# A change to a kernel

A Trainium2 kernel in raw Bass. Each change is traced through the code before it is run; then its result is given, and at the end why.

## The inputs

From the reference program:

~~~python
kernel_name = 'mk_prb_d1_jaxref_r4_b30741'
_drawn_inputs = setup_inputs
def setup_inputs(seed: int=0):
    np.random.seed(seed)
    _w = jnp.asarray
    def _L0_attn_setup():
        import jax, jax.numpy as jnp
        import numpy as np
        import math
        D_MODEL = 256
        NUM_HEADS = 16
        def alibi_slopes(num_heads):
            x = (2 ** 8) ** (1.0 / num_heads)
            return jnp.array([1.0 / x ** (i + 1) for i in range(num_heads)], dtype=jnp.float32)
        key = jax.random.key(seed)
        k1, k2 = jax.random.split(key)
        x = jax.random.normal(k1, (4, 512, D_MODEL), dtype=jnp.float32)
        W_kqv = jax.random.normal(k2, (3 * D_MODEL, D_MODEL), dtype=jnp.float32) * (1.0 / math.sqrt(D_MODEL))
        return {'x': x, 'W_kqv': W_kqv}
    _L0_attn_in = _L0_attn_setup()
    def _L0_ffn_setup():
        import jax, jax.numpy as jnp
        import numpy as np
        B, S, D = (1, 512, 256)
        E, K, F = (8, 2, 352)
        NS = 2
        SCALE = 2.5
        def _swiglu_mlp(x, wg, wu, wd):
            return jax.nn.silu(x @ wg) * (x @ wu) @ wd
        key = jax.random.key(seed)
        ks = jax.random.split(key, 8)
        s = 0.02
        return {'hidden_states': jax.random.normal(ks[0], (B, S, D), jnp.float32), 'gate_w': jax.random.normal(ks[1], (E, D), jnp.float32) * s, 'w_gate': jax.random.normal(ks[2], (E, D, F), jnp.float32) * s, 'w_up': jax.random.normal(ks[3], (E, D, F), jnp.float32) * s, 'w_down': jax.random.normal(ks[4], (E, F, D), jnp.float32) * s, 'sw_gate': jax.random.normal(ks[5], (D, F * NS), jnp.float32) * s, 'sw_up': jax.random.normal(ks[6], (D, F * NS), jnp.float32) * s, 'sw_down': jax.random.normal(ks[7], (F * NS, D), jnp.float32) * s}
    _L0_ffn_in = _L0_ffn_setup()
    _d = {'L0_attn_x': _L0_attn_in['x'], 'L0_attn_W_kqv': _L0_attn_in['W_kqv'], 'L0_ffn_gate_w': _L0_ffn_in['gate_w'], 'L0_ffn_w_gate': _L0_ffn_in['w_gate'], 'L0_ffn_w_up': _L0_ffn_in['w_up'], 'L0_ffn_w_down': _L0_ffn_in['w_down'], 'L0_ffn_sw_gate': _L0_ffn_in['sw_gate'], 'L0_ffn_sw_up': _L0_ffn_in['sw_up'], 'L0_ffn_sw_down': _L0_ffn_in['sw_down']}
    _x0 = _d['L0_attn_x']
    _d['L0_attn_x'] = jax.random.normal(jax.random.fold_in(jax.random.key(seed), 1), (8, 1024, 256), dtype=_x0.dtype)
    del _x0
    return _d
def setup_inputs(seed=0):
    import zlib
    import numpy as np
    out = dict(_drawn_inputs(seed))
    spreads = {}
    factors = {}
    for name, (base, spread) in spreads.items():
        noise = np.random.default_rng([zlib.crc32(name.encode()), seed]).standard_normal(out[name].shape)
        drawn = base * np.exp(spread * noise) if base else spread * noise
        out[name] = jnp.asarray(drawn.astype(out[name].dtype))
    for name, factor in factors.items():
        out[name] = (out[name] * factor).astype(out[name].dtype)
    return out
~~~

## The kernel

This version passes the check below. Parts that the changes do not touch are left out, as marked.

~~~python
from contextlib import ExitStack
import numpy as np
import concourse.bass as bass
from concourse import mybir
F32 = mybir.dt.float32
F32R = mybir.dt.float32r
I32 = mybir.dt.int32
ALU = mybir.AluOpType
ACT = mybir.ActivationFunctionType
AX = mybir.AxisListType
ds = bass.ds
P = 128
B, S, D = 8, 1024, 256
T = B * S
H, HD = 16, 16
E, F = 8, 352
# ... lines 17 to 20 left out
NBLK = T // P
TT = 512
TB = TT // P
# ... lines 24 to 29 left out
GROUPS = B * H // 4
GH = 4
HQ = S // 2
NK = S // P
QR = 4 * HD
S1_ROWS = QR + 2
S2_ROWS = QR + 3
def hold(eng, sem, value, passed):
    eng.wait_ge(sem, value).then_inc(passed, 1)
class Chain:
    def __init__(self, eng, sem, base=0, passed=None):
        self.eng, self.sem, self.base, self.passed, self.k = eng, sem, base, passed, 0
    def link(self, ins):
        ins.then_inc(self.sem, 1)
        self.k += 1
        if self.passed is None:
            self.eng.wait_ge(self.sem, self.base + self.k)
        else:
            hold(self.eng, self.sem, self.base + self.k, self.passed)
# ... lines 49 to 57 left out
def build(nc, x, wqkv, gate_wt, w_gate, w_up, w_down, sw_gate, sw_up, sw_down, ident_in, tri_in, ali, out):
    with ExitStack() as kernel_ctx:
        def dram(name, shape, dt=F32):
            return nc.dram_tensor(name, shape, dt, kind="Internal").ap()
        scratch = dict(
# ... lines 63 to 66 left out
            ali=dram("ali_scratch", [H + 1, 2, S]),
            credit=dram("credit_scratch", [2, P, 1]),
            base=dram("base_scratch", [T, D]),
            yr=dram("yr_scratch", [MOE_TILES * P, D]),
        )
        def sb(name, shape, dt=F32):
            return kernel_ctx.enter_context(nc.sbuf_tensor(name, shape, dt))
# ... lines 74 to 83 left out
            def sb(name, shape, dt=F32):
                return early_ctx.enter_context(nc.sbuf_tensor(name, shape, dt))
# ... lines 86 to 115 left out
def stage(nc, ctx, keep):
    def sb(name, shape, dt=F32):
        return ctx.enter_context(nc.sbuf_tensor(name, shape, dt))
    def ps(name, shape, dt=F32):
        return ctx.enter_context(nc.psum_tensor(name, shape, dt))
    def sem(name):
        return keep["ctx"].enter_context(nc.semaphore(name))
    return sb, ps, sem
def project(nc, keep, scratch, x, wqkv, gate_wt, sw_gate, sw_up, sw_down, ident_in, tri_in, ali):
    with ExitStack() as ctx:
        sb, ps, sem = stage(nc, ctx, keep)
# ... lines 127 to 139 left out
        ve, root, newt, half = sb("ve", [P, TB]), sb("root", [P, TB]), sb("newt", [P, TB]), sb("half", [P, TB])
        lt, cmp_a, cmp_b, pos = (sb(n, [P, NBLK, E]) for n in ("lt", "cmp_a", "cmp_b", "pos"))
        top, chosen = sb("top", [P, NBLK]), sb("chosen", [P, 2, NBLK, E])
        both, carry, run = (sb(n, [P, E, NBLK]) for n in ("both", "carry", "run"))
        region = sb("region", [P, E])
        zeros = cmp_a[:].rearrange("p n e -> p (n e)").bitcast(I32)
        p_xt = ps("p_xt", [P, KD, TT])
        p_qk = [ps(f"p_qk{i}", [P, TT]) for i in range(2)]
        p_v = ps("p_v", [P, TB, D])
        p_g = ps("p_g", [P, TT])
        names = ("w_in ali_st const_in iota_done x_in0 x_in1 ve_ready pow_ready xn_ready xt_ps xt_hi_ok xt_lo_ok "
                 "qk_ps qk_hi_ok qk_lo_ok v_ps v_ok g_ps g_read m_ready cnt_ps "
                 "passed xn_st0 xn_st1 qk_st0 qk_st1 v_st0 v_st1 zero_st dve_ln dve_sel dve_pro pool_pro "
# ... lines 153 to 156 left out
        def _(sp):
            sp.dma_start(w32[:], wqkv.rearrange("(k p) n -> p k n", p=P)).then_inc(s["w_in"], 16)
            sp.dma_start(g32[:], gate_wt.rearrange("(k p) e -> p k e", p=P)).then_inc(s["w_in"], 16)
            sp.dma_start(ident[:], ident_in).then_inc(s["const_in"], 16)
            sp.dma_start(tri[:], tri_in).then_inc(s["const_in"], 16)
            sp.dma_start(scratch["ali"], ali).then_inc(s["ali_st"], 16)
            for i in range(2):
                sp.sem_inc(s[f"qk_st{i}"], 16)
                sp.sem_inc(s[f"v_st{i}"], 16)
            vr = scratch["v"].rearrange("(n b p) d -> n p b d", p=P, b=TB)
            def load_shared(i):
                cols = slice(i * F, (i + 1) * F)
                load_expert(sp, keep, sw_gate[:, cols], sw_up[:, cols], sw_down[cols], s["sw_in"])
            def tile(n, u, turn, first, last):
                pick_n = (lambda a, m: a[m]) if isinstance(n, int) else (
                    lambda a, m: a[ds(m, 1)].rearrange("o p b d -> p (o b) d"))
                if first:
                    load_shared(0)
                sp.wait_ge(s["qk_lo_ok"], 4 * n + 4)
                for hl in range(2):
                    sp.dma_start(scratch["qk"][hl].rearrange("(c p) t -> p c t", p=P)[:, :, ds(n * TT, TT)],
                                 qk_out[u][:, hl].bitcast(F32)).then_inc(s[f"qk_st{u}"], 16)
                sp.wait_ge(s["v_ok"], n + 1)
                sp.dma_start(pick_n(vr, n), v_out[u][:]).then_inc(s[f"v_st{u}"], 16)
            steps(sp, NT, 2, tile, apart=2)
            sp.wait_ge(s["split"], 6)
            load_shared(1)
            for i in range(2):
                sp.wait_ge(s[f"xn_st{i}"], 16 * (NT // 2))
                sp.wait_ge(s[f"qk_st{i}"], 32 * (NT // 2) + 16)
                sp.wait_ge(s[f"v_st{i}"], 16 * (NT // 2 + 1))
            sp.wait_ge(s["ali_st"], 16)
            sp.wait_ge(s["zero_st"], 16)
        @block.gpsimd
        def _(pool):
# ... lines 192 to 197 left out
            def store(n, u):
                hold(pool, s["xn_ready"], n + 1, s["passed"])
# ... lines 200 to 203 left out
            g.memset(half[:], -0.5).then_inc(s["iota_done"], 1)
            g.iota(em8[:], [[1, E]], base=-E, channel_multiplier=0,
                   allow_small_or_imprecise_dtypes=True).then_inc(s["iota_done"], 1)
            g.iota(region[:], [[T, E]], base=0, channel_multiplier=0,
                   allow_small_or_imprecise_dtypes=True).then_inc(s["iota_done"], 1)
            g.iota(keep["token"][:], [[P, NBLK]], base=0, channel_multiplier=1).then_inc(s["iota_done"], 1)
# ... lines 210 to 213 left out
            def power(n):
                hold(pool, s["ve_ready"], n + 1, s["passed"])
                g.tensor_tensor(root[:], ve[:], half[:], ALU.pow).then_inc(s["pow_ready"], 1)
# ... lines 217 to 220 left out
            def tile(n, u, turn, first, last):
# ... lines 222 to 231 left out
        def _(dve):
            v = nc.vector
            pro = Chain(dve, s["dve_pro"])
# ... lines 235 to 243 left out
            def moments(n, u, turn):
                c = Chain(dve, s["dve_ln"], n * LN_LINKS, s["passed"])
# ... lines 246 to 252 left out
                v.tensor_scalar(ve[:], mv[:, :, 1], EPS, None, ALU.add).then_inc(s["ve_ready"], 1)
                return c
            def normalise(c, n, u, turn):
                dve.wait_ge(s["pow_ready"], n + 1)
                c.link(v.tensor_tensor(newt[:], root[:], root[:], ALU.mult))
                c.link(v.tensor_tensor(newt[:], newt[:], ve[:], ALU.mult))
                c.link(v.tensor_scalar(newt[:], newt[:], -0.5, 1.5, ALU.mult, ALU.add))
                c.link(v.tensor_tensor(newt[:], newt[:], root[:], ALU.mult))
                if not (isinstance(n, int) and n < 2):
                    dve.wait_ge(s[f"xn_st{u}"], 16 * turn)
                for b in range(TB):
                    last = v.tensor_scalar(xn[u][:, b], x_sb[u][:, b], mv[:, b, 0:1], newt[:, b:b + 1],
                                           ALU.subtract, ALU.mult)
                last.then_inc(s["xn_ready"], 1)
                assert c.k == LN_LINKS
# ... lines 268 to 273 left out
            def tile(n, u, turn, first, last):
# ... lines 275 to 277 left out
                for chunk in range(4):
# ... lines 279 to 284 left out
                    v.scalar_tensor_tensor(qk_out[u][:, 1, chunk], p_qk[chunk % 2][:], 1.0 if chunk < 2 else 1 / 16,
                                           qk_out[u][:, 0, chunk].bitcast(F32), ALU.mult,
# ... lines 287 to 291 left out
            c = Chain(dve, s["dve_sel"])
# ... lines 293 to 297 left out
            def pick_top(src, k):
                c.link(v.tensor_reduce(top[:], src, AX.X, ALU.max))
                c.link(v.tensor_tensor(cmp_a[:], src, wide(top), ALU.is_equal))
                c.link(v.tensor_tensor(cmp_b[:], cmp_a[:], em, ALU.mult))
                c.link(v.tensor_reduce(pick[:, k], cmp_b[:], AX.X, ALU.min))
                c.link(v.tensor_tensor(chosen[:, k], em, wide(pick[:, k]), ALU.is_equal))
            pick_top(lg, 0)
            c.link(v.scalar_tensor_tensor(lt[:], chosen[:, 0], -1e30, lg, ALU.mult, ALU.add))
            pick_top(lt[:], 1)
            v.tensor_tensor(both[:].rearrange("p e n -> p n e"), chosen[:, 0], chosen[:, 1],
                            ALU.add).then_inc(s["m_ready"], 1)
# ... lines 309 to 312 left out
            c.link(v.tensor_tensor_scan(flat, carry[:].rearrange("p e n -> p (e n)"), total, 0.0, ALU.mult, ALU.add))
            v.tensor_copy(count[:], run[:, :, NBLK - 1])
            c.link(v.tensor_tensor(both[:].rearrange("p e n -> p (e n)"), flat, total, ALU.subtract))
            c.link(v.tensor_tensor(pos[:], before, both[:].rearrange("p e n -> p n e"), ALU.add))
            c.link(v.tensor_tensor(pos[:], pos[:], region[:, None, :].to_broadcast([P, NBLK, E]), ALU.add))
            for k in range(2):
                c.link(v.tensor_tensor(cmp_b[:], pos[:], chosen[:, k], ALU.mult))
                c.link(v.tensor_reduce(slot[:, k], cmp_b[:], AX.X, ALU.add))
            v.tensor_copy(keep["slot_i"][:], slot[:])
        @block.scalar
        def _(act):
            a = nc.scalar
            def split_x(n, u):
                act.wait_ge(s["xt_ps"], n + 1)
                a.copy(xt_hi[u][:], p_xt[:]).then_inc(s["xt_hi_ok"], 1)
            split_x(0, 0)
            def tile(n, u, turn, first, last):
# ... lines 330 to 337 left out
                a.copy(v_out[u][:], p_v[:]).then_inc(s["v_ok"], 1)
            steps(act, NT, 2, tile)
        @block.tensor
        def _(pe):
# ... lines 342 to 359 left out
            def tile(n, u, turn, first, last):
                pe.wait_ge(s["xt_lo_ok"], n + 1)
                xs = lambda b: [lambda k, w=w: w[u][:, k, b * P:(b + 1) * P] for w in (xt_hi, xt_lo)]
                if not first:
                    pe.wait_ge(s["g_read"], n)
                for b in range(TB):
                    ins = products(p_g[:, b * E:(b + 1) * E], xs(b), [lambda k, w=w: w[:, k] for w in (g_hi, g_lo)])
                ins.then_inc(s["g_ps"], 1)
                for c in range(4):
                    if c == 2 and not last:
                        turn_x(n + 1, 1 - u)
                    if not (first and c < 2):
# ... lines 372 to 374 left out
                if not first:
                    pe.wait_ge(s["v_ok"], n)
                for b in range(TB):
                    ins = products(p_v[:, b], xs(b), [lambda k, w=w: w[:, k, 2 * D:3 * D] for w in (w_hi, w_lo)])
                ins.then_inc(s["v_ps"], 1)
# ... lines 380 to 384 left out
def experts(nc, keep, scratch, x, w_gate, w_up, w_down):
    with ExitStack() as ctx:
        sb, ps, sem = stage(nc, ctx, keep)
# ... lines 388 to 402 left out
        base, end, one8 = sb("base", [P, E]), sb("end", [P, E]), sb("one8", [P, E])
# ... lines 404 to 406 left out
        p_x = ps("pe_x", [P, KD, P])
        p_gate, p_up = ps("p_gate", [P, 512]), ps("p_up", [P, 512])
        p_h, p_y = ps("pe_h", [P, 3, P]), ps("pe_y", [P, 512])
        names = ("passed w_in split tab tiles_ready pool_pro copied scat")
# ... lines 411 to 417 left out
        def io(eng, q, n, src, dst, ids_of=None, residual=None):
# ... lines 419 to 426 left out
            for i in range(XB):
                eng.sem_inc(q[f"y_st{i}"], 16)
# ... lines 429 to 436 left out
            def step(j, u, turn, first, last):
# ... lines 438 to 440 left out
                else:
                    load(j + XB - 1, (u + XB - 1) % XB, None if first else j)
                if not first:
# ... lines 444 to 449 left out
            steps(eng, n, XB, step, apart=XB - 1)
# ... lines 451 to 454 left out
        def _(pool):
            g = nc.gpsimd
            g.memset(one8[:], 1.0).then_inc(s["pool_pro"], 1)
            g.iota(tile_no, [[1, MOE_TILES]], base=0, channel_multiplier=0,
                   allow_small_or_imprecise_dtypes=True).then_inc(s["pool_pro"], 1)
            with pool.Fori(0, NT) as n:
                g.tensor_copy(slot_c[:], keep["slot_i"][:, :, ds(n * TB, TB)]).then_inc(s["copied"], 1)
                g.tensor_copy(token_c[:], keep["token"][:, ds(n * TB, TB)]).then_inc(s["copied"], 1)
                hold(pool, s["copied"], 2 * n + 2, s["passed"])
# ... lines 464 to 468 left out
                hold(pool, s["scat"], n * (16 * 2 * TB) + 16 * 2 * TB, s["passed"])
# ... lines 470 to 473 left out
            def step(j, u, turn, first, last):
                hold(pool, rt[f"id_in{u}"], 16 * (turn + 1), s["passed"])
                g.indirect_dma_start(x_sb[u][:], None, scratch["xn"],
                                     bass.IndirectOffsetOnAxis(ids[u][:], 0)).then_inc(rt[f"x_in{u}"], 16)
            steps(pool, MOE_TILES, XB, step)
        def pe_stream(pe, q, n, subs, gu, dn, gu_off, dn_off):
# ... lines 480 to 486 left out
            def project_up(j, u, off, up):
                i = 0
                for k in range(KD):
                    for a, b in ((0, 0), (0, 1), (1, 0)):
                        ins = t.matmul((p_gate, p_up)[up][:, 0:F], xt[a][u % 2][:, k],
# ... lines 492 to 494 left out
                ins.then_inc(q["up_ps" if up else "gate_ps"], 1)
            def turn_h(job):
                pe.wait_ge(q["h_ok"], job + 1)
                for c, rows in enumerate(FC):
                    ins = t.transpose(p_h[0:rows, c], h_sb[:, c * P:c * P + rows], ident[:])
                ins.then_inc(q["ht_ps"], 1)
# ... lines 501 to 512 left out
            def step(j, u, turn, first, last):
                if first:
                    turn_x(0, 0, 0)
                for sub in range(subs):
# ... lines 517 to 521 left out
                    if not (first and sub == 0):
# ... lines 523 to 529 left out
            steps(pe, n, XB, step, lead=2)
# ... lines 531 to 538 left out
        def act_stream(act, q, n, subs):
            a = nc.scalar
            def split_x(j, par):
                act.wait_ge(q["xt_ps"], j + 1)
                a.copy(xt[0][par][:], p_x[:]).then_inc(q["xt_hi"], 1)
            def step(j, u, turn, first, last):
                par = u % 2
                if first:
                    split_x(0, 0)
                for sub in range(subs):
# ... lines 549 to 555 left out
                    a.copy(ht[0][jp][:, 0:2], p_h[:, 0:2])
                    a.copy(ht[0][jp][0:FC[2], 2], p_h[0:FC[2], 2]).then_inc(q["ht_hi"], 1)
            steps(act, n, XB, step)
        def dve_stream(dve, q, n, subs):
# ... lines 560 to 563 left out
            def finish(j, u, turn):
                dve.wait_ge(q["y_ps"], j + 1)
                if subs == NS:
                    dve.wait_ge(q[f"r_in{u}"], 16 * (turn + 1))
                    v.tensor_tensor(y_sb[u][:], p_y[:, 0:D], y_sb[u][:], ALU.add).then_inc(q["y_free"], 1)
# ... lines 569 to 571 left out
            dve.sem_inc(q["y_free"], 1)
            def step(j, u, turn, first, last):
                par = u % 2
                if first:
                    split_x(0, 0)
                for sub in range(subs):
# ... lines 578 to 582 left out
                    v.tensor_tensor(h_sb[:], p_up[:, 0:F], gated[:], ALU.mult).then_inc(q["h_ok"], 1)
                    if sub == 0 and not first:
# ... lines 585 to 588 left out
                    v.tensor_tensor(ht[1][jp][0:FC[2], 2], p_h[0:FC[2], 2], ht[0][jp][0:FC[2], 2].bitcast(F32),
                                    ALU.subtract).then_inc(q["ht_lo"], 1)
                if last:
                    finish(j, u, turn)
            steps(dve, n, XB, step)
        @block.sync
        def _(sp):
            io(sp, sh, NBLK, scratch["xn"], scratch["base"], None, x)
            sp.wait_ge(s["tiles_ready"], 1)
            sp.wait_ge(s["scat"], 16 * 2 * NBLK)
            io(sp, rt, MOE_TILES, scratch["lists"], scratch["yr"], blk_i)
        @block.vector
        def _(dve):
            v = nc.vector
            c = Chain(dve, s["tab"])
            dve.wait_ge(s["pool_pro"], 2)
            c.link(v.tensor_scalar(nt_f[:], count[:], float(P - 1), None, ALU.add))
            c.link(v.tensor_copy(nt_i[:], nt_f[:]))
            c.link(v.tensor_scalar(nt_i[:], nt_i[:], 7, None, ALU.arith_shift_right))
            c.link(v.tensor_copy(nt_f[:], nt_i[:]))
            c.link(v.tensor_tensor_scan(end[:], one8[:], nt_f[:], 0.0, ALU.mult, ALU.add))
            c.link(v.tensor_tensor(base[:], end[:], nt_f[:], ALU.subtract))
            c.link(v.tensor_scalar(t_exp, tile_no, end[0:1, 0:1], None, ALU.is_ge))
            for e in range(1, E - 1):
                c.link(v.scalar_tensor_tensor(t_exp, tile_no, end[0:1, e:e + 1], t_exp, ALU.is_ge, ALU.add))
            c.link(v.tensor_copy(t_blk[:], tile_no))
            for e in range(E):
                c.link(v.tensor_scalar(adj[:, e:e + 1], base[:, e:e + 1], -1.0, float(e * T // P), ALU.mult, ALU.add))
                c.link(v.tensor_scalar(t_cmp, t_exp, float(e), adj[0:1, e:e + 1], ALU.is_equal, ALU.mult))
                c.link(v.tensor_tensor(t_blk[:], t_blk[:], t_cmp, ALU.add))
            c.link(v.tensor_scalar(blk_i[:], t_blk[:], float(E * T // P - 1), None, ALU.min))
            c.link(v.tensor_scalar(w_off_i[:, 0], t_exp, float(GU), None, ALU.mult))
            c.link(v.tensor_scalar(w_off_i[:, 1], t_exp, float(DN), None, ALU.mult))
            c.link(v.tensor_copy(yslot, keep_slot[:]))
            for e in range(E):
                c.link(v.tensor_scalar(base[:, e:e + 1], adj[:, e:e + 1], float(-P), None, ALU.mult))
                for k in range(2):
                    c.link(v.tensor_scalar(keep_slot[:, k], pick[:, k], float(e - E), base[:, e:e + 1],
                                           ALU.is_equal, ALU.mult))
                    c.link(v.tensor_tensor(yslot[:, k], yslot[:, k], keep_slot[:, k], ALU.add))
            v.tensor_copy(keep_slot[:], yslot).then_inc(s["tiles_ready"], 1)
            dve_stream(dve, sh, NBLK, NS)
            dve_stream(dve, rt, MOE_TILES, 1)
        @block.scalar
        def _(act):
            act_stream(act, sh, NBLK, NS)
            act_stream(act, rt, MOE_TILES, 1)
        @block.tensor
        def _(pe):
            pe_stream(pe, sh, NBLK, NS, keep["shared_gu"], keep["shared_dn"],
                      lambda pe, j, sub: sub * GU, lambda pe, j, sub: sub * DN)
            pe.wait_ge(s["split"], 6 * E)
            pe.wait_ge(s["tiles_ready"], 1)
            def offset(row, most):
                return lambda pe, j, sub: pe.value_load(w_off_i[0:1, row, ds(j, 1)], min_val=0, max_val=most)
            pe_stream(pe, rt, MOE_TILES, 1, wgu, wdn, offset(0, (E - 1) * GU), offset(1, (E - 1) * DN))
def attend(nc, keep, scratch, out):
    with ExitStack() as ctx:
        sb, ps, sem = stage(nc, ctx, keep)
        ident, logits, pick, slot, em8 = (keep[k] for k in ("ident", "logits", "pick", "slot", "em8"))
        NB_OP = 3
        k_op = [sb(f"k_op{i}", [S2_ROWS, GH, S], F32R) for i in range(NB_OP)]
        q_op = [sb(f"q_op{i}", [96, GH, S], F32R) for i in range(NB_OP)]
# ... lines 652 to 658 stand in the diff
        rec = sb("rec", [P, 4, GH])
        att = sb("att", [P, 2 * NK, D])
        base_c = [sb(f"base_c{i}", [P, D]) for i in range(2)]
        y_c = [[sb(f"y_c{k}{i}", [P, D]) for i in range(2)] for k in range(2)]
        fin = sb("fin", [P, 3, NK, D])
        slot_i = sb("yslot_i", [P, 2, NBLK], I32)
        col_i = [sb(f"col_i{i}", [P, 2], I32) for i in range(2)]
        col_w = [sb(f"col_w{i}", [P, 2]) for i in range(2)]
        wts = sb("wts", [P, 2, NBLK])
# ... lines 668 to 677 stand in the diff
        k_in = [sem(f"t_k_in{u}") for u in range(NB_OP)]
        v_in_s = [sem(f"t_v_in{u}") for u in range(NB_OP)]
# ... lines 680 to 703 stand in the diff
            emit(0, 0, 0, False, True)
            with eng.Fori(0, turns) as i:
                for r in range(3):
                    emit(i * 3 + (1 + r), (1 + r) % 3, i + (1 + r) // 3, True, True)
            emit(GROUPS - 1, (GROUPS - 1) % 3, (GROUPS - 1) // 3, True, False)
        def following(u, turn):
            return (u + 1) % 3, turn + (1 if u == 2 else 0)
        block = ctx.enter_context(nc.Block())
# ... lines 712 to 718 stand in the diff
            def load(g, u):
                b, hg = g // (H // GH), g % (H // GH)
                for base, op, parts in ((0, k_op, (0, 1, 0, 1)), (D, q_op, (0, 0, 1, 1))):
                    for r, hl in enumerate(parts):
                        sp.dma_start(op[u][r * HD:(r + 1) * HD].bitcast(F32),
                                     qk[hl][ds(hg * (GH * HD) + base, GH * HD), ds(b * S, S)]
                                     .rearrange("(h d) t -> d h t", d=HD)).then_inc(k_in[u], 16)
                sp.dma_start(k_op[u][QR:QR + 2].bitcast(F32),
                             ali[ds(hg * GH, GH)].rearrange("h a t -> a h t")).then_inc(k_in[u], 16)
                sp.dma_start(v_in[u][:], scratch["v"][ds(b * S, S), ds(hg * (GH * HD), GH * HD)]
                             .rearrange("(k p) c -> p k c", p=P)).then_inc(v_in_s[u], 16)
            def send_max(g, u):
                for c in range(CHUNKS):
                    half, h = divmod(c, GH)
                    sp.wait_ge(s["m_ok"], g * CHUNKS + (c + 1))
                    sp.dma_start(q_op[u][QR + 2:QR + 3, h, half * HQ:(half + 1) * HQ]
                                 .rearrange("o (q c) -> o q c", q=4).bitcast(F32),
# ... lines 736 to 741 stand in the diff
                    if has_prev:
                        sp.wait_ge(s["pv_done"], g * (2 * NK) + NK)
                    load((g + 2) % GROUPS, (u + 2) % 3)
                if has_next:
                    send_max(g + 1, following(u, turn)[0])
            groups(sp, group)
            for i in range(NB_OP):
                n_loads = len([g for g in range(GROUPS + 1) if g % 3 == i])
                sp.wait_ge(k_in[i], n_loads * 16 * 9)
                sp.wait_ge(v_in_s[i], n_loads * 16)
            for half in range(2):
                sp.wait_ge(s["fin_ok"], half + 1)
                ring = (B - 1) % 2 * NK + 4 * half
                rows = ((B - 1) * NK + 4 * half) * P
                sp.dma_start(out[rows:rows + 4 * P].rearrange("(q p) d -> p q d", p=P),
                             att[:, ring:ring + 4]).then_inc(s["fin_st"], 16)
            sp.wait_ge(s["fin_st"], 32)
        @block.gpsimd
        def _(pool):
# ... lines 761 to 769 stand in the diff
            for i in range(2):
                pool.dma_start(scratch["credit"][i], wts[:, 0, 0:1]).then_inc(s[f"o_st{i}"], 16)
            CPB = 7
            def combine(n, u, turn, ring):
                c = Chain(pool, s["pool_c"], n * CPB + 1, s["passed"])
                pool.dma_start(base_c[u][:], scratch["base"][ds(n * P, P)]).then_inc(s[f"base_in{u}"], 16)
                c.link(g_.tensor_copy(col_w[u][:], wts[:, :, ds(n, 1)].rearrange("p a o -> p (a o)")))
                c.link(g_.tensor_copy(col_i[u][:], slot_i[:, :, ds(n, 1)].rearrange("p a o -> p (a o)")))
                for k in range(2):
                    g_.indirect_dma_start(y_c[k][u][:], None, scratch["yr"],
                                          bass.IndirectOffsetOnAxis(col_i[u][:, k:k + 1], 0)).then_inc(s[f"yg_in{u}"], 16)
                hold(pool, s[f"base_in{u}"], 16 * (turn + 1), s["passed"])
                hold(pool, s[f"o_st{u}"], 16 * (turn + 1), s["passed"])
                acc = base_c[u]
                c.link(g_.tensor_tensor(acc[:], acc[:], att[:, ds(ring, 1)].rearrange("p o d -> p (o d)"), ALU.add))
                hold(pool, s[f"yg_in{u}"], 32 * (turn + 1), s["passed"])
                for k in range(2):
                    y = y_c[k][u]
                    c.link(g_.tensor_scalar(y[:], y[:], col_w[u][:, k:k + 1], None, ALU.mult))
                    c.link(g_.tensor_tensor(acc[:], acc[:], y[:], ALU.add))
                assert c.k == CPB
                pool.sem_inc(s["c_ok"], 1)
                pool.dma_start(out[ds(n * P, P)], acc[:]).then_inc(s[f"o_st{u}"], 16)
            GB = H // GH
            with pool.Fori(0, B - 1) as b:
                hold(pool, s["att_ok"], b * (GB * 2) + GB * 2, s["passed"])
                with pool.Fori(0, NK // 2) as i:
                    for u in range(2):
                        combine(b * NK + i * 2 + u, u, b * (NK // 2) + i, (b % 2) * NK + i * 2 + u)
            first = (B - 1) * NK
            pool.dma_start(fin[:, 0], scratch["base"][first * P:].rearrange("(q p) d -> p q d", p=P)).then_inc(s["fin_base"], 16)
            for q in range(NK):
                for k in range(2):
                    g_.indirect_dma_start(fin[:, 1 + k, q], None, scratch["yr"],
                                          bass.IndirectOffsetOnAxis(slot_i[:, k, first + q:first + q + 1], 0)
                                          ).then_inc(s["fin_y"], 16)
            for i in range(2):
                pool.wait_ge(s[f"o_st{i}"], 16 * ((B - 1) * NK // 2 + 1))
        @block.vector
        def _(dve):
            v = nc.vector
            c = Chain(dve, s["dve_w"])
            lg = logits[:].rearrange("p (n e) -> p n e", e=E)
            wide = lambda a: a[:, :, None].to_broadcast([P, NBLK, E])
            c.link(v.tensor_reduce(t64[:], lg, AX.X, ALU.max))
            v.tensor_tensor(ex[:], lg, wide(t64), ALU.subtract).then_inc(s["sub_ok"], 1)
            def weights():
                dve.wait_ge(s["ex_ok"], 1)
                c.link(v.tensor_reduce(z64[:], ex[:], AX.X, ALU.add))
                c.link(v.reciprocal(t64[:], z64[:]))
                c.link(v.tensor_tensor(ex[:], ex[:], wide(t64), ALU.mult))
                em = em8[:, None, :].to_broadcast([P, NBLK, E])
                for k in range(2):
                    c.link(v.tensor_tensor(cmp_[:], em, wide(pick[:, k]), ALU.is_equal))
                    c.link(v.tensor_tensor(cmp_[:], cmp_[:], ex[:], ALU.mult))
                    c.link(v.tensor_reduce(wts[:, k], cmp_[:], AX.X, ALU.add))
                c.link(v.tensor_tensor(t64[:], wts[:, 0], wts[:, 1], ALU.add))
                c.link(v.tensor_scalar(t64[:], t64[:], 1e-20, None, ALU.add))
                c.link(v.reciprocal(z64[:], t64[:]))
                for k in range(2):
# ... lines 830 to 849 stand in the diff
                dst = att[:, ds((b % 2) * NK + 4 * half, 4), ds(hg * (GH * HD), GH * HD)]
                v.tensor_tensor(dst.rearrange("p q (h c) -> p q h c", h=GH), ot[:, :, :, 0:HD],
# ... lines 852 to 887 stand in the diff
                    final(1)
            groups(dve, group)
        @block.scalar
        def _(act):
            a = nc.scalar
# ... lines 893 to 899 stand in the diff
                if c >= 4 or not (isinstance(g, int) and g == 0):
                    act.wait_ge(m_in[c % 4], g * 32 + 16 * (c // 4))
                a.copy(m_row[c % 4][:], p2[bank][0:4, 0:P]).then_inc(s["s2_read"], 1)
                act.wait_ge(s["s2_read"], use + 4)
                act.sem_inc(s["m_ok"], 1)
            def spread_v(g, u, turn):
                act.wait_ge(v_in_s[u], 16 * (turn + 1))
# ... lines 907 to 914 stand in the diff
            def group(g, u, turn, has_prev, has_next):
                base, r = ring2(g), 0
                nu, nt = following(u, turn)
                for n in range(UNITS):
                    half, kb, h = n // HALF, n % HALF // GH, n % GH
                    act.wait_ge(s["s2_ps"], base + (r + 1))
                    if h == 0:
                        act.wait_ge(s["pv_done"], g * (2 * NK) + (half * NK + kb - 3 + NK))
                    a.activation(probs[kb % 4][:, h], p2[bank2(r)][:], ACT.Exp).then_inc(s["s2_read"], 1)
                    r += 1
                    if n in TURN_AT and has_next:
                        row_copy(g + 1, base + r, bank2(r), TURN_AT[n])
                        r += 1
                    if n % HALF == OUT_COPY and (n >= HALF or has_prev):
                        output_copy(*((g, 0) if n >= HALF else (g - 1, 1)))
                    if n == V_SPREAD and has_next:
                        spread_v(g + 1, nu, nt)
                if not has_next:
                    output_copy(g, 1)
            groups(act, group)
        @block.tensor
        def _(pe):
            t = nc.tensor
# ... lines 938 to 949 stand in the diff
                half, kb, h = n // HALF, n % HALF // GH, n % GH
                pe.wait_ge(s["s2_read"], use + 1)
                if kb == 0:
                    pe.wait_ge(m_in[h], g * 32 + 16 * (half + 1))
                t.matmul(p2[bank][:], k_op[u][0:S2_ROWS, h, kb * P:(kb + 1) * P],
                         q_op[u][0:S2_ROWS, h, half * HQ:(half + 1) * HQ], start=True, stop=True).then_inc(s["s2_ps"], 1)
            def products(g, u, half, kb, read):
                pe.wait_ge(s["s2_read"], read)
                if kb == 0:
# ... lines 959 to 985 stand in the diff
                    r2 += 1
                    if has_next:
                        if n == 0:
# ... lines 989 to 997 stand in the diff
                        products(g - 1, (u + 2) % 3, 1, NK - 1, b2 + 2)
                    elif l % GH == 2 and n != 2:
                        kb = l // GH - 1
                        if kb >= 0:
                            products(g, u, half, kb, read[n - 3])
                        else:
                            products(g, u, 0, NK - 1, read[n - 3])
                    if l == OUT_TURN and (half or has_prev):
                        turn_output(*((g, 0) if half else (g - 1, 1)), b1 + r1, bank1(not has_prev, r1))
                        r1 += 1
                if not has_next:
                    products(g, u, 1, NK - 1, read[UNITS - 1])
                    turn_output(g, 1, b1 + r1, bank1(not has_prev, r1))
            groups(pe, group)
def kernel(L0_attn_x, L0_attn_W_kqv, L0_ffn_gate_w, L0_ffn_w_gate, L0_ffn_w_up, L0_ffn_w_down,
           L0_ffn_sw_gate, L0_ffn_sw_up, L0_ffn_sw_down):
    import concourse.bacc as bacc
    from concourse.bass_utils import run_bass_kernel_spmd
    f32 = np.float32
    ratio = (2 ** 8) ** (1.0 / H)
    slopes = np.array([1.0 / ratio ** (i + 1) for i in range(H)], dtype=f32)
    bias = slopes[:, None] * (np.arange(S) - (S - 1)).astype(f32)[None, :]
    top = (bias.view(np.uint32) & np.uint32(0xFFFFF000)).view(f32)
    ali = np.zeros((H + 1, 2, S), f32)
    ali[:H, 0], ali[:H, 1], ali[H] = top, bias - top, 1.0
    arrays = {
        "x": np.ascontiguousarray(L0_attn_x).reshape(T, D),
        "wqkv": np.ascontiguousarray(np.asarray(L0_attn_W_kqv).T),
        "gate_wt": np.ascontiguousarray(np.asarray(L0_ffn_gate_w).T),
        "w_gate": np.ascontiguousarray(L0_ffn_w_gate),
        "w_up": np.ascontiguousarray(L0_ffn_w_up),
        "w_down": np.ascontiguousarray(L0_ffn_w_down),
        "sw_gate": np.ascontiguousarray(L0_ffn_sw_gate),
        "sw_up": np.ascontiguousarray(L0_ffn_sw_up),
        "sw_down": np.ascontiguousarray(L0_ffn_sw_down),
        "ident": np.eye(P, dtype=f32),
        "tri": np.triu(np.ones((P, P), f32), 1),
        "ali": ali,
    }
    nc = bacc.Bacc("TRN2", target_bir_lowering=False, num_devices=1)
    args = [nc.dram_tensor(f"in_{k}", a.shape, mybir.dt.from_np(a.dtype), kind="ExternalInput").ap()
            for k, a in arrays.items()]
    out = nc.dram_tensor("out_0", (T, D), F32, kind="ExternalOutput").ap()
    build(nc, *args, out)
    r = run_bass_kernel_spmd(nc, [{f"in_{k}": a for k, a in arrays.items()}], core_ids=[0])
    return r.results[0]["out_0"].reshape(B, S, D)
~~~

## The check

Each version is built for the chip and then run in the instruction-level simulator with its race detector on. The run must end, and the outputs must be finite and agree with the reference within bounds. A version can fail by a data race, a semaphore race, a deadlock, NaN or inf, wrong values, a read of memory that it has not written, or a refusal by the build. The simulator fills memory that was never written with NaN and refuses most reads of bytes that still belong to an earlier tile.

## Change 1, to the kernel above

~~~diff
--- before.py
+++ after.py
@@ -652,7 +652,6 @@
         v_in = [sb(f"v_in{i}", [P, NK, GH * HD]) for i in range(NB_OP)]
         v_op = [sb(f"v_op{i}", [P, NK, GH, 32]) for i in range(NB_OP)]
         probs = [sb(f"probs{i}", [P, GH, HQ]) for i in range(4)]
-        mx = [sb(f"mx{i}", [P, 4, 2]) for i in range(2)]
         neg = [sb(f"neg{i}", [P, 4], F32R) for i in range(2)]
         m_row = [sb(f"m_row{i}", [4, P], F32R) for i in range(4)]
         o_sb = [sb(f"o_sb{i}", [P, HQ]) for i in range(2)]
@@ -668,10 +667,10 @@
         ex, cmp_ = (fin[:, 0, 2 * i:2 * i + 2].rearrange("p q d -> p (q d)").rearrange("p (n e) -> p n e", e=E)
                     for i in range(2))
         t64, z64 = sb("t64", [P, NBLK]), sb("z64", [P, NBLK])
-        p1 = [ps(f"p1_{i}", [P, 512]) for i in range(3)]
+        p1 = [ps(f"p1_{i}", [P, S]) for i in range(2)]
         p2 = [ps(f"p2_{i}", [P, 512]) for i in range(3)]
-        p_o = [ps(f"p_o{i}", [P, HQ]) for i in range(2)]
-        names = ("passed ones_in init s1_ps s1_read s2_ps s2_read neg_ok m_ok pv_done v_ok o_ok rec_ok att_ok sub_ok "
+        p_o = ps("p_o", [P, HQ])
+        names = ("passed ones_in init init_v s1_ps s1_read s2_ps s2_read m_ok pv_done v_ok o_ok rec_ok att_ok sub_ok "
                  "ex_ok w_ready dve_w pool_c col_ok o_st0 o_st1 c_ok base_in0 base_in1 yg_in0 yg_in1 fin_base fin_y "
                  "dve_f fin_ok fin_st")
         s = {n: sem("t_" + n) for n in names.split()}
@@ -680,24 +679,24 @@
         m_in = [sem(f"t_m_in{c}") for c in range(4)]
         UNITS = 2 * NK * GH
         HALF = UNITS // 2
-        MAX_UNITS = 2 * GH * 4 * 2
-        CHUNK = 8
+        MAX_UNITS = 2 * GH * 4
+        CHUNK = 4
         CHUNKS = MAX_UNITS // CHUNK
         AHEAD = [min(MAX_UNITS, MAX_UNITS * (n + 1) // (UNITS - 3)) for n in range(UNITS)]
-        TURN_AT = {CHUNK * c + 10: c for c in range(CHUNKS - 1)} | {UNITS - 1: CHUNKS - 1}
-        OUT_COPY, OUT_TURN = 6, 12
+        TURN_AT = {2 * CHUNK * c + 10: c for c in range(CHUNKS - 1)} | {UNITS - 1: CHUNKS - 1}
+        OUT_COPY, OUT_TURN = 3, 12
         V_SPREAD = 20
         R1 = MAX_UNITS + 2
         R2 = UNITS + CHUNKS
         def ring1(g, first):
             return MAX_UNITS if first else g * R1 + (MAX_UNITS - 1)
         def bank1(first, r):
-            return ((MAX_UNITS if first else MAX_UNITS - 1) + r) % 3
+            return ((MAX_UNITS if first else MAX_UNITS - 1) + r) % 2
         def ring2(g):
             return g * R2 + CHUNKS
         def bank2(r):
             return (CHUNKS + r) % 3
-        assert R1 % 3 == 0 and R2 % 3 == 0
+        assert R1 % 2 == 0 and R2 % 3 == 0
         def groups(eng, emit):
             turns = (GROUPS - 2) // 3
             assert turns * 3 == GROUPS - 2
@@ -712,7 +711,6 @@
         @block.sync
         def _(sp):
             qk, ali = scratch["qk"], scratch["ali"]
-            sp.wait_ge(s["init"], 2 * NB_OP)
             for i in range(NB_OP):
                 sp.dma_start(k_op[i][QR + 2:QR + 3].bitcast(F32),
                              ali[H:H + 1, 0:1].to_broadcast([1, GH, S])).then_inc(s["ones_in"], 16)
@@ -736,6 +734,7 @@
                                  m_row[c % 4][:].bitcast(F32)).then_inc(m_in[c % 4], 16)
             load(0, 0)
             load(1, 1)
+            sp.wait_ge(s["init"], NB_OP)
             send_max(0, 0)
             def group(g, u, turn, has_prev, has_next):
                 if has_next and not (isinstance(g, int) and g + 2 >= GROUPS):
@@ -761,9 +760,9 @@
             g_ = nc.gpsimd
             for i in range(NB_OP):
                 g_.memset(q_op[i][QR:96].bitcast(F32), 1.0).then_inc(s["init"], 1)
-                pool.wait_ge(s["init"], 2 * i + 1)
-                g_.memset(v_op[i][:], 1.0).then_inc(s["init"], 1)
-                pool.wait_ge(s["init"], 2 * i + 2)
+            pool.wait_ge(s["init"], NB_OP)
+            for i in range(NB_OP):
+                g_.memset(v_op[i][:], 1.0).then_inc(s["init_v"], 1)
             g_.tensor_copy(slot_i[:], slot[:]).then_inc(s["pool_c"], 1)
             pool.wait_ge(s["pool_c"], 1)
             pool.wait_ge(s["w_ready"], 1)
@@ -830,20 +829,16 @@
                     ins = v.scalar_tensor_tensor(wts[:, k], wts[:, k], ROUTE_SCALE, z64[:], ALU.mult, ALU.mult)
                 ins.then_inc(s["w_ready"], 1)
             dve.sem_inc(s["c_ok"], 2 * NK)
-            dve.sem_inc(s["s1_read"], 3)
-            def max_unit(g, use, bank, w):
+            dve.sem_inc(s["s1_read"], 2)
+            def max_unit(use, bank, w):
                 dve.wait_ge(s["s1_ps"], use + 1)
-                r = w % CHUNK
-                m = mx[w // CHUNK % 2]
-                v.tensor_reduce(m[:, r // 2, r % 2:r % 2 + 1], p1[bank][:], AX.X, ALU.max).then_inc(s["s1_read"], 1)
-                if r == CHUNK - 1:
-                    dve.wait_ge(s["s1_read"], use + 4)
-                    v.tensor_reduce(neg[w // CHUNK % 2][:], m[:], AX.X, ALU.max, negate=True).then_inc(s["neg_ok"], 1)
+                v.tensor_reduce(neg[w // CHUNK % 2][:, w % CHUNK:w % CHUNK + 1], p1[bank][:], AX.X, ALU.max,
+                                negate=True).then_inc(s["s1_read"], 1)
             def output(g, half, use, bank):
                 x_no = g * 2 + half
                 b, hg = g // (H // GH), g % (H // GH)
                 dve.wait_ge(s["s1_ps"], use + 1)
-                ot = p1[bank][:].rearrange("p (q h c) -> p q h c", q=4, h=GH)
+                ot = p1[bank][:, 0:512].rearrange("p (q h c) -> p q h c", q=4, h=GH)
                 v.reciprocal(rec[:], ot[:, :, :, HD]).then_inc(s["rec_ok"], 1)
                 dve.wait_ge(s["c_ok"], b * NK + NK)
                 dve.wait_ge(s["rec_ok"], x_no + 1)
@@ -852,36 +847,36 @@
                                 rec[:, :, :, None].to_broadcast([P, 4, GH, HD]), ALU.mult).then_inc(s["att_ok"], 1)
                 dve.wait_ge(s["att_ok"], x_no + 1)
                 dve.sem_inc(s["s1_read"], 1)
-            FIN_LINKS = 3 * 4
-            def final(half):
-                cf = Chain(dve, s["dve_f"], half * FIN_LINKS)
+            def last_terms():
+                cf = Chain(dve, s["dve_f"])
                 dve.wait_ge(s["fin_base"], 16)
                 dve.wait_ge(s["fin_y"], 16 * 2 * NK)
+                for k in range(2):
+                    for q in range(NK):
+                        n = (B - 1) * NK + q
+                        ins = v.scalar_tensor_tensor(fin[:, 0, q], fin[:, 1 + k, q], wts[:, k, n:n + 1],
+                                                     fin[:, 0, q], ALU.mult, ALU.add)
+                    cf.link(ins)
+            def final(half):
                 ring = (B - 1) % 2 * NK + 4 * half
-                for step in range(3):
-                    for q in range(4):
-                        acc = att[:, ring + q]
-                        n = (B - 1) * NK + 4 * half + q
-                        if step == 0:
-                            cf.link(v.tensor_tensor(acc, acc, fin[:, 0, 4 * half + q], ALU.add))
-                        else:
-                            cf.link(v.scalar_tensor_tensor(acc, fin[:, step, 4 * half + q], wts[:, step - 1, n:n + 1],
-                                                           acc, ALU.mult, ALU.add))
-                dve.sem_inc(s["fin_ok"], 1)
+                acc = att[:, ring:ring + 4]
+                v.tensor_tensor(acc, acc, fin[:, 0, 4 * half:4 * half + 4], ALU.add).then_inc(s["fin_ok"], 1)
             for w in range(MAX_UNITS):
-                max_unit(0, w, w % 3, w)
+                max_unit(w, w % 2, w)
             weights()
             def group(g, u, turn, has_prev, has_next):
                 base, r, w = ring1(g, not has_prev), 0, 0
                 for n in range(UNITS):
                     if has_next:
                         while w < AHEAD[n]:
-                            max_unit(g + 1, base + r, bank1(not has_prev, r), w)
+                            max_unit(base + r, bank1(not has_prev, r), w)
                             w, r = w + 1, r + 1
                     if n % HALF == OUT_TURN and (n >= HALF or has_prev):
                         pg, ph = (g, 0) if n >= HALF else (g - 1, 1)
                         output(pg, ph, base + r, bank1(not has_prev, r))
                         r += 1
+                    if n == HALF - 1 and not has_next:
+                        last_terms()
                 if not has_next:
                     final(0)
                     output(g, 1, base + r, bank1(not has_prev, r))
@@ -893,7 +888,7 @@
             act.wait_ge(s["sub_ok"], 1)
             a.activation(ex[:], ex[:], ACT.Exp).then_inc(s["ex_ok"], 1)
             act.sem_inc(s["s2_read"], 3)
-            act.sem_inc(s["o_ok"], 2)
+            act.sem_inc(s["o_ok"], 1)
             act.sem_inc(s["pv_done"], NK)
             def row_copy(g, use, bank, c):
                 act.wait_ge(s["s2_ps"], use + 1)
@@ -907,8 +902,8 @@
                 a.copy(v_op[u][:, :, :, 0:HD], v_in[u][:].rearrange("p k (h d) -> p k h d", h=GH)).then_inc(s["v_ok"], 1)
             def output_copy(g, half):
                 act.wait_ge(s["pv_done"], (g * 2 + half) * NK + 2 * NK)
-                a.copy(o_sb[half][:], p_o[half][:]).then_inc(s["o_ok"], 1)
-            act.wait_ge(s["init"], 2 * NB_OP)
+                a.copy(o_sb[half][:], p_o[:]).then_inc(s["o_ok"], 1)
+            act.wait_ge(s["init_v"], NB_OP)
             spread_v(0, 0, 0)
             for c in range(CHUNKS):
                 row_copy(0, c, c % 3, c)
@@ -938,12 +933,14 @@
             def max_unit(u, use, bank, w):
                 chunk, r = divmod(w, CHUNK)
                 half, h = divmod(chunk, GH)
-                qb, kh = 4 * half + r // 2, r % 2
+                qb = 4 * half + r
                 pe.wait_ge(s["s1_read"], use + 1)
-                t.matmul(p1[bank][:], q_op[u][0:S1_ROWS, h, qb * P:(qb + 1) * P],
-                         k_op[u][0:S1_ROWS, h, kh * 512:(kh + 1) * 512], start=True, stop=True).then_inc(s["s1_ps"], 1)
-            def turn_max(g, use, bank, c):
-                pe.wait_ge(s["neg_ok"], g * CHUNKS + (c + 1))
+                for kh in range(2):
+                    ins = t.matmul(p1[bank][:, kh * 512:(kh + 1) * 512], q_op[u][0:S1_ROWS, h, qb * P:(qb + 1) * P],
+                                   k_op[u][0:S1_ROWS, h, kh * 512:(kh + 1) * 512], start=True, stop=True)
+                ins.then_inc(s["s1_ps"], 1)
+            def turn_max(read, use, bank, c):
+                pe.wait_ge(s["s1_read"], read)
                 pe.wait_ge(s["s2_read"], use + 1)
                 t.transpose(p2[bank][0:4, 0:P], neg[c % 2][:].bitcast(F32), ident[:]).then_inc(s["s2_ps"], 1)
             def score_unit(g, u, use, bank, n):
@@ -959,27 +956,31 @@
                     pe.wait_ge(s["v_ok"], g + 1)
                     pe.wait_ge(s["o_ok"], g * 2 + (half + 1))
                 for h in range(GH):
-                    ins = t.matmul(p_o[half][32 * h:32 * h + 32], v_op[u][:, kb, h], probs[kb % 4][:, h],
+                    ins = t.matmul(p_o[32 * h:32 * h + 32], v_op[u][:, kb, h], probs[kb % 4][:, h],
                                    start=(kb == 0), stop=(kb == NK - 1))
                 ins.then_inc(s["pv_done"], 1)
             def turn_output(g, half, use, bank):
-                pe.wait_ge(s["o_ok"], g * 2 + (half + 3))
+                pe.wait_ge(s["o_ok"], g * 2 + (half + 2))
                 pe.wait_ge(s["s1_read"], use + 1)
                 for q in range(4):
                     ins = t.transpose(p1[bank][:, q * P:(q + 1) * P], o_sb[half][:, q * P:(q + 1) * P], ident[:])
                 ins.then_inc(s["s1_ps"], 1)
             pe.wait_ge(s["ones_in"], 16 * NB_OP)
             pe.wait_ge(k_in[0], 16 * 9)
+            pe.wait_ge(s["init"], 1)
             for w in range(MAX_UNITS):
-                max_unit(0, w, w % 3, w)
-                if w % CHUNK == 2 and w >= CHUNK:
-                    turn_max(0, w // CHUNK - 1, (w // CHUNK - 1) % 3, w // CHUNK - 1)
-            turn_max(0, CHUNKS - 1, (CHUNKS - 1) % 3, CHUNKS - 1)
+                max_unit(0, w, w % 2, w)
+                if w % CHUNK == 1 and w >= CHUNK:
+                    c = w // CHUNK - 1
+                    turn_max(CHUNK * (c + 1) + 2, c, c % 3, c)
+            turn_max(MAX_UNITS + 2, CHUNKS - 1, (CHUNKS - 1) % 3, CHUNKS - 1)
+            pe.wait_ge(s["init"], NB_OP)
             def group(g, u, turn, has_prev, has_next):
                 b1, r1, w = ring1(g, not has_prev), 0, 0
                 b2, r2 = ring2(g), 0
                 nu, nt = following(u, turn)
                 read = {}
+                maxed = {}
                 for n in range(UNITS):
                     score_unit(g, u, b2 + r2, bank2(r2), n)
                     read[n] = b2 + (r2 + 4)
@@ -989,9 +990,10 @@
                             pe.wait_ge(k_in[nu], (nt + 1) * (16 * 9))
                         while w < AHEAD[n]:
                             max_unit(nu, b1 + r1, bank1(not has_prev, r1), w)
+                            maxed[w] = b1 + (r1 + 3)
                             w, r1 = w + 1, r1 + 1
                         if n in TURN_AT:
-                            turn_max(g + 1, b2 + r2, bank2(r2), TURN_AT[n])
+                            turn_max(maxed[CHUNK * (TURN_AT[n] + 1) - 1], b2 + r2, bank2(r2), TURN_AT[n])
                             r2 += 1
                     half, l = divmod(n, HALF)
                     if l == 2 and half == 0 and has_prev:
~~~

### Trace

1. Hunks in order.
 - `mx` goes; `neg`, `m_row`, `o_sb` stay.
 - `p1` becomes two `[P, S]` PSUM tensors, `p_o` becomes one; `init_v` added, `neg_ok` dropped.
 - `MAX_UNITS` 32, `CHUNK` 4, new `TURN_AT` formula, `OUT_COPY` 3, `bank1` modulo 2.
 - SP: the `init` wait moves from before the loads to before `send_max`.
 - Pool: `q_op` memsets count on `init`, `v_op` memsets on `init_v`.
 - DVE: `max_unit` reduces 1024 columns straight into `neg`; `output` reads `[:, 0:512]`; `last_terms` added, `final` shortened.
 - ACT: `o_ok` seed 1, copies from the single `p_o`, waits on `init_v`.
 - PE: two matmuls per unit, `turn_max` waits on `s1_read`, new `o_ok` thresholds, `init` waits, `maxed`.

2. PSUM space and operands. `p1` takes 2 × 4 KiB = 4 banks, `p2` 3, `p_o` 1: exactly 8. Each `p1` matmul writes `kh * 512:(kh + 1) * 512`, one 2 KiB bank, with `start=True`. The Trainium skill (Advanced Engine Details) says that one instruction may read several PSUM banks, so the 1024-column reduce is legal. `neg` was already an F32R output of a negated max. `p_o[32 * h:32 * h + 32]` slices a tensor that is no longer a list. SBUF shrinks.

3. `p1` ring. The seed of `s1_read` is 2 and unit `use` waits for `use + 1`, so it needs `use - 1` reads, meaning unit `use - 2` is read. Use 0 and use 1 pass at once; use 2 needs 3, the first reduce. Group 0 starts at 32, does 32 maxima and one output, and ends at 65. Group 1 starts at `34 + 31` = 65, with `bank1` = 31 % 2 = 1 = 65 % 2. Each middle group uses 34 numbers, which is even, so parity holds. The last group has outputs at n=12, n=44 and after the loop on both engines. At a given n both engines place maxima before the output, so numbering matches.

4. Does PE read `neg` only after four reduces? Unit `use` being read corresponds to 2 + use + 1 = `use + 3`, which is `maxed[w] = b1 + (r1 + 3)`. In the prologue chunk 0 ends at use 3: 6 = `CHUNK * (c + 1) + 2`. The last is 34 = `MAX_UNITS + 2`. The output's `dve.sem_inc(s["s1_read"], 1)` is a sequencer instruction and could run early, but it stands behind `dve.wait_ge(s["att_ok"], x_no + 1)`, whose producer follows the reduces in a FIFO engine. The count is exact.

5. Is `maxed[...]` defined at every turn? `AHEAD[n]` = 32(n+1)//61. At n=10 it is 5 (w 3 exists); n=18 gives 9 against 8; n=34 gives 18 against 16; n=58 gives 30 against 28; n=63 gives 32. No KeyError arises.

6. Can DVE overwrite `neg[c % 2]` while PE transposes it? The removed `neg_ok` never guarded this direction. Chunk c+2 starts at w=4c+8. For c=0 it is issued at n=17, after the turn at n=10; for c=1, n=24 after 18; for c=5, w=28 at n=55 after 50. In the prologue turn c is at w=4c+5, before 4c+8. DVE first waits `s1_ps` from that later matmul, and PE matmuls complete in program order. Across groups, turn 6 at n=58 and turn 7 at n=63 precede w=0 and w=4 of the next group. The transposed read is closed.

7. Column meaning: `qb = 4 * half + r` goes to column r, and both key halves fall into one reduce. This equals the old maximum of two partial maxima. Still eight chunks, so `m_ok`, `m_in`, `m_row` and `R2` = 72 are unchanged.

8. Single `p_o`. Let x = 2g + half. The first product waits for `o_ok` ≥ x+1, and with seed 1 that means x copies: the previous item left `p_o`. `turn_output` waits x+2, its own copy. For x=0: 1 passes, then 2. For x=63: 64, then 65 = 1 + 64 copies. Accumulation groups of four heads lie in different quadrants. `o_sb[half]` is rewritten by copy x+2, whose `pv_done` wait follows `turn_output(x)` in PE order.

9. Can the single buffer deadlock? PE issues the last product of half 1 of g-1 at n=2, then ACT copies after activation 3, then PE needs it at n=6. ACT needs scores 0 to 3 and that product, all ahead of PE's stop. In the middle, the product at n=34 is followed by the copy at ACT n=35 and PE's need at n=38. PE's turn at n=34 needs only DVE reads and earlier `p2` reads. No cycle.

10. Initialisation. The `q_op` memset covers partitions 64 to 95; loads write 0 to 63 of `q_op` and rows 0 to 66 of `k_op`, so early loads touch disjoint bytes. `send_max` writes row 66 of `q_op`, after `init` ≥ 3. PE reads rows 64 and 65 of `q_op[0]` after `init` ≥ 1. Might a later memset supply that 1? Each memset covers the same partitions, each Q7 core goes on only after finishing its share, and completion needs all eight cores, so increments arrive in program order. PE waits for 3 before any group touches `q_op[1]`. `v_op` is whole after `init_v` = 3, before ACT's `spread_v`, and PE reads through `v_ok`.

11. `last_terms` at n=31 of group 31. `fin_base` and `fin_y` come from Pool after it handles batch 6, needing `att_ok` ≥ 56, outputs of groups 0 to 27, which DVE finished. Pool waits on nothing later of DVE, so this ends. The k=0 trip writes eight separate `fin[:, 0, q]`; `cf.link(ins)` waits for the last, FIFO covers the others, then k=1 reads them. The second link precedes `final`. `fin_y` waits the full 256. `wts` has not changed since `weights`.

12. `final(half)` adds base-plus-experts to `att`, whose last writer is waited by `att_ok`. `final(0)` signals on completion, SP then stores four slots while `output(g, 1)` writes the other four. `final(1)` signals 2. Sums are reordered only by rounding. Operands have equal shape `[P, 4, D]` and one start quadrant.

13. Weighing. No fault is established. The riskiest new access is PE's transpose of `neg` without `neg_ok`, closed by `pe.wait_ge(s["s1_read"], read)` with the exact count of step 4; next is the partial wait `init` ≥ 1, closed by Pool's per-core order. The forecast is a pass, with residual doubt about how the detector sees that partial wait.

Verdict before the run: it passes the check (chance of passing: 85 in 100).

### Result

The version passed the check.

## Why change 1 passed

A near version failed with a data race:

~~~text
RaceCondition: Serialization hazard (Pool instruction with Q7 core 0 writing SBUF partitions 64-79 then Pool instruction with Q7 core 4 writing SBUF partitions 64-79): the earlier instruction is Pool instruction #453 and engine Pool is only synchronized with Pool instructions through #450 when the current instruction issues; two Q7 cores both reading, or both writing, the same 16 SBUF partitions at the same time can corrupt data and hang the Pool engine (seen on trn2 hardware). Make the Pool engine wait for the earlier instruction's completion before it issues the current one.
Earlier instruction:
[cut]
~~~

From that version to this one:

~~~diff
--- before.py
+++ after.py
@@ -761,4 +761,5 @@
             for i in range(NB_OP):
                 g_.memset(q_op[i][QR:96].bitcast(F32), 1.0).then_inc(s["init"], 1)
+            pool.wait_ge(s["init"], NB_OP)
             for i in range(NB_OP):
                 g_.memset(v_op[i][:], 1.0).then_inc(s["init_v"], 1)
~~~

The easiest place to break is on Pool, where the `v_op` memsets follow the `q_op` memsets. `g_.memset(q_op[i][QR:96].bitcast(F32), 1.0)` starts at partition 64. Since Q7 cores are counted from the operand's start, core 0 writes 64-79. `g_.memset(v_op[i][:], 1.0)` starts at partition 0, so there core 4 writes 64-79.

The two memsets write different tensors. The hazard is two cores writing the same 16 partitions at once, whichever bytes they touch. The message states this rule. The Trainium skill, GPSIMD Engine Reference, supplies the cause: consecutive Pool instructions are not a barrier between cores.

The added `pool.wait_ge(s["init"], NB_OP)` holds Pool until all three `q_op` memsets have completed. The near version lacks only that line, and its message names core 0 and then core 4 on partitions 64-79. Instruction #453 is likely the last `q_op` memset. Within each loop every memset has the same start, so each core keeps its own partitions, and no wait is needed there. The kernel before the change was protected by its waits `2 * i + 1` and `2 * i + 2` after each memset.

On a chip. No chip run of this version is shown, and a pass in the simulator leaves that open.

The trace in hindsight. The forecast was right. Step 10 comes nearest. It orders the `q_op` memsets among themselves, correctly, but it never compares them with `v_op`, which starts at 0. Step 1 leaves out the added `pool.wait_ge(s["init"], NB_OP)`, and step 13 names the `neg` transpose and the partial `init` wait as the riskiest places. The line that decided between this version and its neighbour was therefore not weighed. The recounts hold: group 1 starting at use 65, 34 uses in each middle group, `maxed` at `use + 3`, `o_ok` at 65, and `att_ok` at 56. The pass settles, for the checker, the doubt about PE's wait for `init` ≥ 1.

To carry over. When waits between Pool memsets are thinned out, compare the start partitions of neighbouring Pool operands. If different starts put different Q7 cores on the same 16 partitions, both reading or both writing, look for a completion wait or an explicit drain between them, even when the tensors are distinct.
